# A change to a kernel

A Trainium2 kernel in raw Bass. Each change is traced through the code before it is run; then its result is given, and at the end why.

## The inputs

From the reference program:

~~~python
kernel_name = 'mk_flamingo_gated_d2_seqx_r8_3d5a85'
~~~

The reference program's inputs, by name, type and shape:

~~~text
x: float32 [4, 512, 128]
ctx_1024: float32 [4, 77, 128]
g_xattn: float32 [2]
g_ffn: float32 [2]
L0_xattn_ln_l_w: float32 [128]
L0_xattn_ln_l_b: float32 [128]
L0_xattn_ln_c_w: float32 [128]
L0_xattn_ln_c_b: float32 [128]
L0_xattn_Wq: float32 [128, 1024]
L0_xattn_Wkv: float32 [128, 2048]
L0_xattn_Wo: float32 [1024, 128]
L0_xattn_bo: float32 [128]
L0_ffn_gate_w: float32 [16, 128]
L0_ffn_gate_b: float32 [16]
L0_ffn_We1: float32 [16, 128, 64]
L0_ffn_be1: float32 [16, 64]
L0_ffn_We2: float32 [16, 64, 128]
L0_ffn_be2: float32 [16, 128]
L0_ffn_We3: float32 [16, 128, 64]
L0_ffn_be3: float32 [16, 64]
L0_ffn_ws1: float32 [128, 128]
L0_ffn_bs1: float32 [128]
L0_ffn_ws2: float32 [128, 128]
L0_ffn_bs2: float32 [128]
L0_ffn_ws3: float32 [128, 128]
L0_ffn_bs3: float32 [128]
L1_ffn_Wg: float32 [128, 8]
L1_ffn_alpha: float32 [8]
L1_ffn_ln_w: float32 [8, 128]
L1_ffn_ln_b: float32 [8, 128]
L1_ffn_fc1_w: float32 [8, 128, 512]
L1_ffn_fc1_b: float32 [8, 512]
L1_ffn_fc2_w: float32 [8, 512, 128]
L1_ffn_fc2_b: float32 [8, 128]
~~~

## The kernel

This version passes the check below. Parts that the changes do not touch are left out, as marked.

~~~python
from contextlib import ExitStack
import concourse.bass as bass
from concourse import mybir
ALU = mybir.AluOpType
ACT = mybir.ActivationFunctionType
AX = mybir.AxisListType
F32 = mybir.dt.float32
U32 = mybir.dt.uint32
F32R = mybir.dt.float32r
P = 128
B, N, D = 4, 512, 128
S = 77
W = 16
C = N // W
H, DH = 16, 64
HS = H * S
E0, F0 = 16, 64
E1, F1 = 8, 512
EPS = 1e-5
BIG = 1e30
KC = [128] * (HS // 128) + [HS % 128]
SCORE_HEADS = [6, 6, 4]
STEPS = S + C - 1
ROWW = W + 1
PADROWS = S + 2 * (C - 1)
E_HI, E_LO = 59874.14171519782, 1.670170079024566e-05
CHOICE = [(0, 32), (32, 64), (64, 92), (92, STEPS)]
R_COMB0, R_EXP1, R_L1 = 22, 6, 12
LO = 32
NROWS = 78
I_CT, I_CLT, I_K, I_V, I_WQ, I_COLS, I_A, I_BT, I_B = 0, 1, 2, 10, 18, 20, 21, 37, 53
N_PREP = I_B + 3 * B
BY_ACT = [n < I_A or n % 2 == 0 for n in range(N_PREP)]
def emptied(n):
    acts = sum(BY_ACT[:n + 1])
    return acts, n + 1 - acts
COL = {"ln_l_w": 0, "ln_l_b": 1, "bo": 2, "bs1": 3, "bs2": 4, "bs3": 5,
       "be1": 6, "be3": 14, "ln_w": 22, "ln_b": 30, "fc2_b": 38, "fc1_b": 46}
def build(nc, a, out, stage=9):
    ctx = ExitStack()
    with ctx:
        at = {}
        def sb(name, shape, dt=F32):
            at[name] = (nc.sbuf_base + 31) // 32 * 32
            return ctx.enter_context(nc.sbuf_tensor(name, shape, dt))
        def part(name, region, words, shape):
            return nc.alloc_sbuf_tensor_at(name, shape, F32R, offset=at[region] + 4 * words)
        def sem(name):
            return ctx.enter_context(nc.semaphore(name))
        X = sb("X", [P, W, D])
        Y = sb("Y", [P, W, D])
# ... lines 52 to 86 left out
        A = sb("A", [P, B, HS])
        R3 = sb("R3", [P, B * HS])
        BT = R3[:, :].rearrange("p (b n) -> p b n", b=B)
# ... lines 90 to 93 left out
        PT = R4[:, :].rearrange("p (k n) -> p k n", k=len(KC))
# ... lines 95 to 131 left out
        def rounded(name, shape):
            return sb(name + "_words", shape), part(name, name + "_words", 0, shape)
# ... lines 134 to 139 left out
        def slots(region, lo, n):
            return region[:, lo:lo + n * N].rearrange("p (s n) -> p s n", s=n)
# ... lines 142 to 171 left out
        def r3(*shape_free, parts=P):
            n = 1
            for q in shape_free:
                n *= q
            v = R3[0:parts, R3o[0]:R3o[0] + n]
            R3o[0] += n
            if len(shape_free) > 1:
                names = " ".join(f"a{k}" for k in range(len(shape_free)))
                v = v.rearrange(f"p ({names}) -> p {names}", **{f"a{k}": q for k, q in enumerate(shape_free)})
            return v
# ... lines 182 to 191 left out
        V = R4[:, STEPS * W:2 * STEPS * W].rearrange("p (t w) -> p t w", w=W)
# ... lines 193 to 209 left out
        PS = ctx.enter_context(nc.psum_tensor("PS", [P, 8, 512], F32))
        def bank(k, n=512, parts=P, lo=0):
            return PS[0:parts, k, lo:lo + n]
        Dscr = nc.dram_tensor("Dscr", [P, PADROWS * ROWW], F32, kind="Internal").ap()
        Vscr = nc.dram_tensor("Vscr", [P, STEPS * W], F32, kind="Internal").ap()
# ... lines 215 to 217 left out
        in_x, in_ctx, in_rows, in_wkv, in_wq, in_wo, in_small, in_e0, in_fc1, in_fc2 = map(sem, [
            "in_x", "in_ctx", "in_rows", "in_wkv", "in_wq", "in_wo", "in_small", "in_e0", "in_fc1", "in_fc2"])
        const0, consts, sel_ready, dve_consts = map(sem, ["const0", "consts", "sel_ready", "dve_consts"])
        ln_math, ln_var, ln_sqrt, ln_shift, ln_dve, ln_act = map(sem, [
            "ln_math", "ln_var", "ln_sqrt", "ln_shift", "ln_dve", "ln_act"])
        t_done, t_evac = map(sem, ["t_done", "t_evac"])
        prep_done, prep_act, prep_dve, misc_act, misc_dve = map(sem, [
            "prep_done", "prep_act", "prep_dve", "misc_act", "misc_dve"])
# ... lines 226 to 229 left out
        in_ln_c, ln_c_done, ln_c_out = map(sem, ["in_ln_c", "ln_c_done", "ln_c_out"])
        be2_split, choice_dve, last_choice = map(sem, ["be2_split", "choice_dve", "last_choice"])
        b1_done, b1_out, fc1_scaled = map(sem, ["b1_done", "b1_out", "fc1_scaled"])
        up0, silu0, glu0, cb0, scaled0, glu_hi_done, glu_lo_done, down0, acc0 = map(sem, [
            "up0", "silu0", "glu0", "cb0", "scaled0", "glu_hi_done", "glu_lo_done", "down0", "acc0"])
        A_hi_done, A_lo_done, lat_part = map(sem, ["A_hi_done", "A_lo_done", "lat_part"])
        w0_hi, w0_lo, x0_lo_done = map(sem, ["w0_hi", "w0_lo", "x0_lo_done"])
        fc_hi, fc_lo, x1_lo_done = map(sem, ["fc_hi", "fc_lo", "x1_lo_done"])
        aab_done, cost_mm, cost_step, cost_sqrt, sq_done = map(sem, [
            "aab_done", "cost_mm", "cost_step", "cost_sqrt", "sq_done"])
# ... lines 240 to 244 left out
        up1, gelu1, cb1, cbs1, gelu_hi_done, gelu_lo_done, down1, y1_used, acc1 = map(sem, [
            "up1", "gelu1", "cb1", "cbs1", "gelu_hi_done", "gelu_lo_done", "down1", "y1_used", "acc1"])
        stored = sem("stored")
        T_LAT, T_X1, T_E0, T_X2, T_DTW, T_G1, T_E1, T_OUT = range(8)
        block = ctx.enter_context(nc.Block())
        xv = a["x"].rearrange("b (c w) d -> (b c) w d", w=W)
        ov = out.rearrange("b (c w) d -> (b c) w d", w=W)
        N_ROWS_DMA = len(COL) + 1
        N_SMALL = 5
        N_CONSTS = 1 + 4 * B + 3
        COST_BANKS = [(0, 6), (6, 12), (12, 16)]
        B_GROUPS = [range(0, 4), range(4, 8), range(8, 10)]
        PT_BANKS = [0, 1, 7]
        COMB_BANKS = [2, 5, 6, 7]
        LN_CTX, LN_LAT, LN_E0, LN_DTW, LN_G1 = range(5)
        LN_BY_ACT = [w for w in range(W) if w % 3 == 1]
        LN_BY_DVE = [w for w in range(W) if w % 3 != 1]
        def ln_wait(eng, k, w=W - 1):
            if k == LN_LAT:
                eng.wait_ge(ln_dve, B + w + 1)
                return
            eng.wait_ge(ln_dve, B + W + len(LN_BY_DVE) * (k - LN_E0) + sum(q <= w for q in LN_BY_DVE))
            if w > 0:
                eng.wait_ge(ln_act, len(LN_BY_ACT) * (k - LN_E0) + sum(q <= w for q in LN_BY_ACT))
# ... lines 269 to 309 left out
        def _(sp):
# ... lines 311 to 360 left out
            for g in range(4):
                sp.wait_ge(t_evac, 4 * T_OUT + g + 1)
                sp.dma_start(ov[:, 4 * g:4 * g + 4, :], X[:, 4 * g:4 * g + 4, :]).then_inc(stored, 16)
            sp.wait_ge(stored, 64)
        @block.gpsimd
        def _(g):
# ... lines 367 to 403 left out
            for k in range(2):
                v = sel0_words[:, :, :].rearrange("k q (e i) -> k q e i", e=2)
                if k:
                    g.wait_ge(sel_ready, 2)
                g.affine_select(out=v, in_=v, compare_op=ALU.not_equal, fill=1.0, base=-LO * k,
                                pattern=[[-2, E0 // 2], [-1, 2], [0, F0]], channel_multiplier=1).then_inc(sel_ready, 1)
                g.affine_select(out=sel1_words[:, :, :], in_=sel1_words[:, :, :], compare_op=ALU.not_equal, fill=1.0,
                                base=-LO * k, pattern=[[-1, E1], [0, P]], channel_multiplier=1).then_inc(sel_ready, 1)
            def lat_copy(n, b, j):
                tokens = T1[:, 4 * j:4 * j + 4, bass.ds(b * C, C)]
                for into in (latb, latb_hi):
                    g.tensor_copy(into[:, j, :].rearrange("p (w c) -> p w c", c=C), tokens).then_inc(lat_part, 1)
                g.wait_ge(lat_part, 2 * n + 2)
                g.tensor_tensor(latb_lo[:, j, :], latb[:, j, :], latb_hi[:, j, :].bitcast(F32), ALU.subtract
                                ).then_inc(lat_slot, 1)
            def lat_step(n, b, j):
                g.wait_ge(score_done, 3 * (n - 3))
                lat_copy(n, b, j)
            def A_low(b):
                g.wait_ge(A_hi_done, b + 1)
                g.tensor_tensor(A_lo[:, b, :], A[:, b, :], A_hi[:, b, :].bitcast(F32), ALU.subtract).then_inc(A_lo_done, 1)
            for j in range(4):
                g.wait_ge(t_evac, 4 * T_LAT + max(j + 1, 2))
                lat_copy(j, 0, j)
            for b in range(B):
# ... lines 429 to 433 left out
            g.tensor_copy(Bs[:, :, :], Bc[:, 0, :, :]).then_inc(b_slot, 1)
            g.wait_ge(sel_ready, 4)
            for words, as_f32r in ((sel0_words, sel0), (sel1_words, sel1)):
                g.tensor_copy(as_f32r[:, :, :], words[:, :, :]).then_inc(sel_ready, 1)
            with g.Fori(0, B - 2) as b:
                lat_step(4 * b + 7, b + 1, 3)
# ... lines 440 to 445 left out
            for words, as_f32r in ((combT_words, combT), (be2_hi_words, be2_hi), (be2_lo_words, be2_lo)):
                g.tensor_copy(as_f32r[:, :], words[:, :]).then_inc(sel_ready, 1)
            g.wait_ge(pv_done, B)
            g.tensor_copy(Bs[:, :, :], Bc[:, B - 1, :, :]).then_inc(b_slot, 1)
# ... lines 450 to 452 left out
            for k in range(4):
                r = slice(4 * k, 4 * k + 4)
                g.wait_ge(t_evac, 4 * T_E0 + k + 1)
                g.tensor_tensor(x0_lo[:, r, :], T1[:, r, :], x0_hi[:, r, :].bitcast(F32), ALU.subtract).then_inc(x0_lo_done, 1)
            g.wait_ge(be2_split, 2)
            g.wait_ge(sel_ready, 9)
            g.tensor_tensor(be2_lo[0:E0, :], be2[0:E0, :], be2_hi[0:E0, :].bitcast(F32), ALU.subtract).then_inc(be2_split, 1)
            g.wait_ge(b1_done, 1)
            for e in range(E1):
# ... lines 462 to 472 left out
            for k in range(4):
                r = slice(4 * k, 4 * k + 4)
                g.wait_ge(t_evac, 4 * T_E1 + k + 1)
                g.tensor_tensor(x1_lo[:, r, :], T2[:, r, :], x1_hi[:, r, :].bitcast(F32), ALU.subtract).then_inc(x1_lo_done, 1)
        @block.vector
        def _(v):
# ... lines 479 to 484 left out
            def col(name, k=0):
                return cols[:, COL[name] + k:COL[name] + k + 1]
            m = [0]
            def ln_step(ins):
                ins.then_inc(ln_math, 1)
                m[0] += 1
            def ln_so_far():
                v.wait_ge(ln_math, m[0])
# ... lines 493 to 525 left out
            def ln_apply(src, dst, ws, i=0, parts=P):
                if ws is LN_BY_DVE:
                    v.scalar_tensor_tensor(out=lnw[:, 12, :], in0=lnw[:, 3, :], scalar=-1.0, in1=lnw[:, 10, :],
                                           op0=ALU.mult, op1=ALU.mult).then_inc(ln_shift, 1)
                for w in ws:
                    v.tensor_scalar(dst[:, w, :], src[:, w, :], lnw[0:parts, 3, w:w + 1],
                                    lnw[0:parts, 10 + i, w:w + 1], ALU.subtract, ALU.mult).then_inc(ln_dve, 1)
            ONE_NORM = [(1.0, EPS)]
            TWO_NORMS = [(1.0 + EPS, EPS * EPS)]
            def add_back(k):
                for g in range(4):
                    v.wait_ge(t_done, 4 * k + g + 1)
                    x4 = X[:, 4 * g:4 * g + 4, :]
                    v.tensor_tensor(x4, bank(g % 2).rearrange("p (w d) -> p w d", w=4), x4, ALU.add).then_inc(t_evac, 1)
            v.wait_ge(in_ctx, 16)
            ln_statistics(LN_CTX, cn[:, :, :], B, lambda w: None, ONE_NORM, S)
# ... lines 542 to 546 left out
            for g in range(4):
                v.wait_ge(t_done, 4 * T_LAT + g + 1)
                v.tensor_scalar(T1[:, 4 * g:4 * g + 4, :], bank(g % 2).rearrange("p (w n) -> p w n", w=4),
                                col("ln_l_w"), col("ln_l_b"), ALU.mult, ALU.add).then_inc(t_evac, 1)
            for n in range(I_A, N_PREP):
                if not BY_ACT[n]:
# ... lines 553 to 556 left out
            def softmax(n, j):
                e = Et[:, j, :]
                eh = e.rearrange("p (h s) -> p h s", h=H)
                v.wait_ge(exp_done, 3 * n + 3)
                v.tensor_scalar(e, e, E_HI, E_LO, ALU.min, ALU.max).then_inc(softmax_step, 1)
                v.wait_ge(softmax_step, 4 * n + 1)
                v.tensor_reduce(sums[:, 0, :], eh, AX.X, ALU.add).then_inc(softmax_step, 1)
                v.wait_ge(softmax_step, 4 * n + 2)
                v.reciprocal(sums[:, 1, :], sums[:, 0, :]).then_inc(softmax_step, 1)
                v.wait_ge(softmax_step, 4 * n + 3)
                v.tensor_tensor(eh, eh, sums[:, 1, :].unsqueeze(2).to_broadcast([P, H, S]), ALU.mult
                                ).then_inc(softmax_step, 1)
            def attention(b, last):
                softmax(4 * b + 2, 2)
                softmax(4 * b + 3, 3)
                if not last:
                    softmax(4 * b + 4, 0)
                    softmax(4 * b + 5, 1)
                v.wait_ge(pv_done, b + 2)
                v.tensor_scalar(T2[:, :, bass.ds(b * C, C)], bank(6).rearrange("p (w c) -> p w c", w=W),
                                col("bo"), tg[:, 0:1], ALU.add, ALU.mult).then_inc(pv_free, 1)
# ... lines 578 to 582 left out
            add_back(T_X1)
            ln_statistics(LN_E0, X, W, lambda w: v.wait_ge(t_evac, 4 * T_X1 + w // 4 + 1), ONE_NORM)
            ln_apply(X, Y, LN_BY_DVE)
            r = [0]
            def did(ins):
                ins.then_inc(route, 1)
                r[0] += 1
            def so_far():
                v.wait_ge(route, r[0])
            def per_token(x, n):
                return x.unsqueeze(2).to_broadcast([P, W, n])
# ... lines 594 to 608 left out
            def comb_low(layer, n):
                for g, k in enumerate(COMB_BANKS):
                    v.wait_ge(comb_hi, 4 * layer + g + 1)
                    r = slice(N * g, N * g + N)
                    v.tensor_tensor(combT[LO:LO + n, r], bank(k, parts=n), combT[0:n, r].bitcast(F32), ALU.subtract
                                    ).then_inc(comb_lo, 1)
# ... lines 615 to 666 left out
            def glu_unit(b, u):
                n = 9 * b + u
                u = u % 9
                v.wait_ge(silu0, n + 1)
                v.scalar_tensor_tensor(out=glu[:, u % 3, :], in0=bank(3 + u % 3),
                                       scalar=col("be3", u - 1) if u else col("bs3"), in1=silu[:, u % 3, :],
                                       op0=ALU.add, op1=ALU.mult).then_inc(glu0, 1)
            def block0(b, last):
                for u in range(9):
                    if u:
                        v.wait_ge(cb0, 8 * b + u)
                        v.wait_ge(glu0, 9 * b + u + 4)
                        v.tensor_tensor(glu[:, u % 3, :], glu[:, u % 3, :], bank(7), ALU.mult).then_inc(scaled0, 1)
                    if not (last and u == 8):
                        glu_unit(b, u + 1)
                    v.wait_ge(glu_hi_done, 9 * b + u + 1)
                    v.tensor_tensor(glu_lo[:, u % 3, :], glu[:, u % 3, :], glu_hi[:, u % 3, :].bitcast(F32),
                                    ALU.subtract).then_inc(glu_lo_done, 1)
# ... lines 685 to 692 left out
            v.memset(bigrow, BIG).then_inc(dtw_init, 1)
            ln_statistics(LN_DTW, X, W, lambda w: v.wait_ge(t_evac, 4 * T_X2 + w // 4 + 1), ONE_NORM)
            ln_apply(X, Y, LN_BY_DVE)
            v.wait_ge(aab_done, 1)
# ... lines 697 to 728 left out
            def running_max(n):
                vn = Vn[:, S - 1 - n, :]
                v.tensor_tensor_scan(run_max[:, n % 2, 1:1 + W], vn, vn, 0.0, ALU.max, ALU.max).then_inc(rises_step, 1)
            def rises_of(n):
                v.tensor_tensor(rises[:, n % 2, :], run_max[:, n % 2, 1:1 + W], run_max[:, n % 2, 0:W], ALU.subtract
                                ).then_inc(rises_step, 1)
# ... lines 735 to 796 left out
            def gelu_low(b, u):
                n = 32 * b + u
                v.wait_ge(gelu_hi_done, n + 1)
                v.tensor_tensor(gelu_lo[:, u % 4, :], gelu[:, u % 4, :], gelu_hi[:, u % 4, :].bitcast(F32),
                                ALU.subtract).then_inc(gelu_lo_done, 1)
            def block1(b, last):
                acc = T1[:, bass.ds(4 * b, 4), :].rearrange("p w n -> p (w n)")
                for u in range(3, 35):
                    if not (last and u > 31):
                        gelu_low(b, u)
                    e, step = (u - 4) // 4, u % 4
                    n = E1 * b + e
                    if last and u > 31 and u < 34:
                        block_out(u - 32)
                    if u > 3 and step == 0:
                        v.wait_ge(cb1, n + 1)
                        v.tensor_copy(cbs[:, e % 2, :], bank(6 + e % 2)).then_inc(cbs1, 1)
                    if u > 3 and step == 1:
                        v.wait_ge(cbs1, n + 1)
                        v.wait_ge(down1, 4 * n + 8)
                        v.scalar_tensor_tensor(out=yt[:, e % 2, :] if e else acc, in0=bank(4 + e % 2),
                                               scalar=col("fc2_b", e), in1=cbs[:, e % 2, :],
                                               op0=ALU.add, op1=ALU.mult).then_inc(y1_used, 1)
                    if step == 2 and e:
                        v.wait_ge(y1_used, n + 3)
                        if e > 1:
                            v.wait_ge(acc1, 7 * b + e - 1)
                        v.tensor_tensor(acc, acc, yt[:, e % 2, :], ALU.add).then_inc(acc1, 1)
            def block_out(g):
                v.wait_ge(t_done, 4 * T_OUT + g + 1)
                x4 = X[:, 4 * g:4 * g + 4, :]
                v.scalar_tensor_tensor(out=x4, in0=bank(g).rearrange("p (w d) -> p w d", w=4), scalar=tg[:, 3:4],
                                       in1=x4, op0=ALU.mult, op1=ALU.add).then_inc(t_evac, 1)
            for u in range(3):
                gelu_low(0, u)
# ... lines 832 to 837 left out
        def _(s):
# ... lines 839 to 843 left out
            def col(name, k=0):
                return cols[:, COL[name] + k:COL[name] + k + 1]
            s.wait_ge(const0, 3)
            brought = []
            def bring(function):
                k = len(brought)
                brought.append(function)
                s.activation(unused[:, k:k + 1], eps_col[:, :], function)
            def ln_root(k, f=1, n=W, parts=P):
                s.wait_ge(ln_var, k + 1)
                s.activation(lnw[0:parts, 8:8 + f, 0:n], lnw[0:parts, 6:6 + f, 0:n], ACT.Sqrt).then_inc(ln_sqrt, 1)
            def ln_apply(k, src, dst):
                s.wait_ge(ln_shift, k - LN_LAT)
                for w in LN_BY_ACT:
                    s.activation(dst[:, w, :], src[:, w, :], ACT.Identity, bias=lnw[:, 12, w:w + 1],
                                 scale=lnw[:, 10, w:w + 1]).then_inc(ln_act, 1)
# ... lines 860 to 887 left out
            def exps(n, jj):
                s.wait_ge(pt_done, 3 * n + 3)
                h0 = 0
                for k, nh in enumerate(SCORE_HEADS):
                    s.wait_ge(score_done, 3 * n + k + 1)
                    s.activation(Et[:, jj % 4, h0 * S:(h0 + nh) * S], bank(2 + (3 * jj + k) % 4, nh * S), ACT.Exp,
                                 scale=DH ** -0.5).then_inc(exp_done, 1)
                    h0 += nh
            def weights_out(n, b, j):
                for g in range(3):
                    s.wait_ge(pt_done, 12 + 3 * n + g + 1)
                    if j == 0 and g == 0:
                        s.wait_ge(pv_done, b + 1)
                    k0 = 4 * g
                    src = PS[:, PT_BANKS[g], :].rearrange("p (k n) -> p k n", k=4)
                    if g < 2:
                        s.activation(PT[:, k0:k0 + 4, P * j:P * j + P], src, ACT.Copy).then_inc(pt_free, 1)
                    else:
                        s.activation(PT[:, 8, P * j:P * j + P], src[:, 0, :], ACT.Copy)
                        s.activation(PT[0:KC[9], 9, P * j:P * j + P], src[0:KC[9], 1, :], ACT.Copy).then_inc(pt_free, 1)
            exps(0, 0)
            exps(1, 1)
            def attention(b, last):
                for j in range(4):
                    if not (last and j > 1):
                        exps(4 * b + j + 2, j + 2)
                    weights_out(4 * b + j, b, j)
# ... lines 915 to 917 left out
            def t_copy(k, dst):
                for g in range(4):
                    s.wait_ge(t_done, 4 * k + g + 1)
                    s.activation(dst[:, 4 * g:4 * g + 4, :], bank(g % 2).rearrange("p (w n) -> p w n", w=4),
                                 ACT.Copy).then_inc(t_evac, 1)
            s.wait_ge(in_e0, 16 * 8)
            for w, w_hi, _ in SPLIT0:
                s.activation(w_hi, w, ACT.Copy).then_inc(w0_hi, 1)
            s.wait_ge(sel_ready, 9)
            for k in (0, LO):
                s.activation(be2_hi[k:k + E0, :], be2[k:k + E0, :], ACT.Copy).then_inc(be2_split, 1)
            bring(ACT.Sqrt)
            ln_root(LN_E0)
            ln_apply(LN_E0, X, Y)
            def t_copy_split(k, full, high):
                for g in range(4):
                    s.wait_ge(t_done, 4 * k + g + 1)
                    src = bank(g % 2).rearrange("p (w n) -> p w n", w=4)
                    s.activation(full[:, 4 * g:4 * g + 4, :], src, ACT.Copy)
                    s.activation(high[:, 4 * g:4 * g + 4, :], src, ACT.Copy).then_inc(t_evac, 1)
            def comb_high(layer, n):
                for g, k in enumerate(COMB_BANKS):
                    s.wait_ge(combT_done, 4 * layer + g + 1)
                    s.activation(combT[0:n, N * g:N * g + N], bank(k, parts=n), ACT.Copy).then_inc(comb_hi, 1)
            s.wait_ge(b_slot, B)
            t_copy_split(T_E0, T1, x0_hi)
            bring(ACT.Exp)
            s.wait_ge(route, 2)
# ... lines 946 to 948 left out
            def silu_unit(b, u):
                s.wait_ge(up0, 9 * b + u + 1)
                u = u % 9
                s.activation(silu[:, u % 3, :], bank(u % 3), ACT.Silu,
                             bias=col("be1", u - 1) if u else col("bs1")).then_inc(silu0, 1)
            def glu_high(b, u):
                n = 9 * b + u
                if u % 9:
                    s.wait_ge(scaled0, 8 * b + u)
                else:
                    s.wait_ge(glu0, n + 4)
                s.wait_ge(down0, n + 1)
                s.activation(glu_hi[:, u % 3, :], glu[:, u % 3, :], ACT.Copy).then_inc(glu_hi_done, 1)
            def block0(b, last):
                for u in range(1, 9):
                    if not (last and u == 8):
                        silu_unit(b, u + 1)
                    glu_high(b, u)
                if not last:
                    silu_unit(b, 10)
                s.wait_ge(down0, 9 * b + 12)
                s.activation(T2[:, bass.ds(4 * b, 4), :], bank(6).rearrange("p (w n) -> p w n", w=4), ACT.Identity,
                             bias=bs2g[:, :], scale=tg[:, 2:3]).then_inc(acc0, 1)
                if not last:
                    glu_high(b, 9)
            s.wait_ge(misc_dve, 1)
            silu_unit(0, 0)
            silu_unit(0, 1)
            glu_high(0, 0)
            with s.Fori(0, B - 1) as b:
                block0(b, False)
            block0(B - 1, True)
            bring(ACT.Sqrt)
            ln_root(LN_DTW)
            ln_apply(LN_DTW, X, Y)
            t_copy(T_DTW, T1)
            ln_wait(s, LN_DTW)
            s.activation(Y2[:, :, :], Y[:, :, :], ACT.Square).then_inc(sq_done, 1)
            s.wait_ge(cost_step, 7)
            s.activation(Dt[:, :, 0:W], Dt[:, :, 0:W], ACT.Sqrt).then_inc(cost_sqrt, 1)
            for e in range(E1):
                s.wait_ge(fc1_scaled, e + 1)
                s.activation(fc1_hi[:, e, :], fc1[:, e, :], ACT.Copy).then_inc(fc_hi, 1)
            s.wait_ge(in_fc2, 16)
            s.wait_ge(choice, len(CHOICE) - 1)
            s.wait_ge(last_choice, 1)
            for e in range(E1):
                s.activation(fc2_hi[:, e, :, :], fc2[:, e, :, :], ACT.Copy).then_inc(fc_hi, 1)
            for b in range(B):
                s.wait_ge(vcol_out, 3)
                s.activation(away[:, b, :], jrow[:, :], ACT.Abs, bias=span[:, 0, b:b + 1]).then_inc(away_done, 1)
            bring(ACT.Sqrt)
            ln_root(LN_G1, 2)
            ln_apply(LN_G1, X, Y)
            t_copy(T_G1, T1)
            t_copy_split(T_E1, T2, x1_hi)
            bring(ACT.Exp)
            s.wait_ge(route, R_COMB0 + R_EXP1)
            s.activation(small[:, 1, :], small[:, 0, :], ACT.Exp).then_inc(route_exp, 1)
            bring(ACT.Gelu_apprx_tanh)
            comb_high(1, E1)
            def gelu_unit(b, u):
                n = 32 * b + u
                s.wait_ge(up1, n + 1)
                s.wait_ge(gelu_lo_done, n + 1)
                s.activation(gelu[:, u % 4, :], bank(u % 4), ACT.Gelu_apprx_tanh, bias=b1c[:, u:u + 1]).then_inc(gelu1, 1)
            def gelu_high(b, u):
                n = 32 * b + u
                s.wait_ge(gelu1, n + 5)
                s.wait_ge(down1, n + 1)
                s.activation(gelu_hi[:, u % 4, :], gelu[:, u % 4, :], ACT.Copy).then_inc(gelu_hi_done, 1)
            s.wait_ge(b1_out, 1)
            with s.Fori(0, B) as b:
                for u in range(32):
                    gelu_unit(b, u)
                    gelu_high(b, u)
        @block.tensor
        def _(pe):
            pe.sem_inc(pt_done, 12)
            pe.sem_inc(pv_done, 1)
            pe.sem_inc(down0, 3)
            pe.sem_inc(down1, 4)
            def t_set(k, src, ready, after=None):
                for g in range(4):
                    n = 4 * k + g
                    if n > 1:
                        pe.wait_ge(t_evac, n - 1)
                    for w in range(4 * g, 4 * g + 4):
                        ready(w)
                        ins = pe.transpose(bank(g % 2, P, lo=P * (w % 4)), src[:, w, :], ident[:, :])
                    ins.then_inc(t_done, 1)
                    if after and g:
                        after(g - 1)
                if after:
                    after(3)
            def warm(n, k=7):
                for _ in range(n):
                    pe.matmul(bank(k, P), ident[:, :], ident[:, :], start=True, stop=True)
            def normed(k):
                return lambda w: ln_wait(pe, k, w)
            def logits(k, weights, n):
                def group(g):
                    pe.wait_ge(t_evac, 4 * k + g + 1)
                    for w in range(4 * g, 4 * g + 4):
                        ins = pe.matmul(bank(7, n, lo=n * w), T1[:, w, :], weights, start=True, stop=True)
                    if g == 3:
                        ins.then_inc(logits_done, 1)
                return group
            def transpose_comb(n):
                for g, k in enumerate(COMB_BANKS):
                    for q in range(4):
                        ins = pe.transpose(bank(k, P, n, P * q), comb[:, 4 * g + q, 0:n], ident[:, :])
                    ins.then_inc(combT_done, 1)
            def item(n):
                if n >= 4:
                    q = emptied(n - 4)
                    pe.wait_ge(prep_act if BY_ACT[n - 4] else prep_dve, q[0] if BY_ACT[n - 4] else q[1])
                return 2 + n % 4
            def have(n):
                q = emptied(n)
                pe.wait_ge(prep_act, q[0])
                if q[1]:
                    pe.wait_ge(prep_dve, q[1])
            pe.wait_ge(consts, 1)
            warm(14)
            pe.wait_ge(in_ctx, 16)
            for b in range(B):
                ins = pe.transpose(bank(2, S, lo=S * b), cn[:, b, :], ident[0:S, 0:S])
            ins.then_inc(prep_done, 1)
            pe.wait_ge(in_ln_c, 32)
            pe.transpose(bank(6, 2), ln_c_rows[:, :], ident[0:2, 0:2]).then_inc(ln_c_done, 1)
            pe.wait_ge(ln_dve, B)
            for b in range(B):
                ins = pe.transpose(bank(3, S, lo=S * b), cln[:, b, :], ident[0:S, 0:S])
            ins.then_inc(prep_done, 1)
            pe.wait_ge(in_wkv, 16)
            have(I_CLT)
            for q in range(16):
                k = item(I_K + q)
                pe.matmul(bank(k, B * S), wkv[:, P * q:P * q + P], clT, start=True, stop=True).then_inc(prep_done, 1)
            pe.wait_ge(in_wq, 16)
            for g in range(2):
                k = item(I_WQ + g)
                for q in range(4):
                    ins = pe.transpose(bank(k, P, lo=P * q), wq[:, P * (4 * g + q):P * (4 * g + q + 1)], ident[:, :])
                ins.then_inc(prep_done, 1)
            pe.wait_ge(in_rows, 16 * N_ROWS_DMA)
            k = item(I_COLS)
            pe.transpose(bank(k, NROWS), rows[:, :], ident[0:NROWS, 0:NROWS])
            pe.transpose(bank(k, E0, lo=NROWS), gate_rows[:, :], ident[0:E0, 0:E0]).then_inc(prep_done, 1)
            t_set(T_LAT, Y, normed(LN_LAT))
            have(I_COLS)
            for h in range(H):
                k = item(I_A + h)
                r = slice(DH * (h % 2), DH * (h % 2) + DH)
                pe.matmul(bank(k, B * S), wqT[r, P * (h // 2):P * (h // 2) + P], kT[r, h // 2, :],
                          start=True, stop=True).then_inc(prep_done, 1)
            pe.wait_ge(in_wo, 16)
            have(I_A - 1)
            for h in range(H):
                k = item(I_BT + h)
                r = slice(DH * (h % 2), DH * (h % 2) + DH)
                pe.matmul(bank(k, B * S), wo[r, h // 2, :], vT[r, h // 2, :], start=True, stop=True).then_inc(prep_done, 1)
            have(I_B - 1)
            pe.wait_ge(const0, 12)
            for b in range(B):
                for g, ks in enumerate(B_GROUPS):
                    k = item(I_B + 3 * b + g)
                    for q in ks:
                        ins = pe.transpose(bank(k, P, KC[q], P * (q % 4)), BT[:, b, P * q:P * q + KC[q]], ident[:, :])
                    ins.then_inc(prep_done, 1)
            have(N_PREP - 1)
            def split_product(dst, w_hi, w_lo, x_hi, x_lo, start=True, stop=True, before_last=None):
                pe.matmul(dst, w_lo, x_hi, start=start, stop=False)
                pe.matmul(dst, w_hi, x_lo, start=False, stop=False)
                if before_last is not None:
                    pe.wait_ge(*before_last)
                return pe.matmul(dst, w_hi, x_hi, start=False, stop=stop)
            def scores(n, b, jj):
                pe.wait_ge(lat_slot, n + 1)
                h0 = 0
                for k, nh in enumerate(SCORE_HEADS):
                    m = 3 * jj + k
                    if jj >= 3:
                        pe.wait_ge(exp_done, 3 * n + k - 3)
                    elif m >= 4:
                        pe.wait_ge(exp_done, m - 3)
                    a_hi, a_lo = (q[:, bass.ds(b, 1), h0 * S:(h0 + nh) * S].rearrange("p b n -> p (b n)")
                                  for q in (A_hi, A_lo))
                    split_product(bank(2 + m % 4, nh * S), latb_hi[:, jj % 4, :], latb_lo[:, jj % 4, :], a_hi, a_lo
                                  ).then_inc(score_done, 1)
                    h0 += nh
            def transpose_weights(n, j):
                pe.wait_ge(softmax_step, 4 * n + 4)
                for g, ks in enumerate(B_GROUPS):
                    pe.wait_ge(pt_free, 3 * n + g + 1)
                    for q in ks:
                        ins = pe.transpose(bank(PT_BANKS[g], P, KC[q], P * (q % 4)),
                                           Et[:, j, P * q:P * q + KC[q]], ident[:, :])
                    ins.then_inc(pt_done, 1)
            def attention(b, last):
                for j in range(4):
                    transpose_weights(4 * b + j, j)
                    if not (last and j > 0):
                        scores(4 * b + j + 3, b if j < 1 else b + 1, j + 3)
                pe.wait_ge(b_slot, b + 1)
                pe.wait_ge(pv_free, b + 1)
                pe.wait_ge(pt_free, 3 + 3 * (4 * b + 3) + 3)
                for q, kc in enumerate(KC):
                    ins = pe.matmul(bank(6), Bs[0:kc, q, :], PT[0:kc, q, :], start=(q == 0), stop=(q == len(KC) - 1))
                ins.then_inc(pv_done, 1)
            pe.wait_ge(t_evac, 4 * T_LAT + 4)
            pe.wait_ge(A_lo_done, B)
            for n in range(3):
                scores(n, 0, n)
            with pe.Fori(0, B - 1) as b:
                attention(b, False)
            attention(B - 1, True)
            pe.wait_ge(pv_free, 1 + B)
            t_set(T_X1, T2, lambda w: None)
            warm(24)
            t_set(T_E0, Y, normed(LN_E0), logits(T_E0, cols[:, NROWS:NROWS + E0], E0))
            pe.wait_ge(sel_ready, 9)
            pe.wait_ge(be2_split, 3)
            def up_unit0(b, u, before_last=None):
                n = 9 * b + u
                if u > 8:
                    b, u = b + 1, u - 9
                x_hi, x_lo = (q[:, bass.ds(4 * b, 4), :].rearrange("p w n -> p (w n)") for q in (x0_hi, x0_lo))
                pe.wait_ge(glu0, n + 1)
                w1_hi, w1_lo, w3_hi, w3_lo = (
                    (q[:, 2 * u - 2:2 * u, :].rearrange("p e i -> p (e i)") if u else shared[:, :])
                    for q, shared in ((we1_hi, ws1_hi), (we1_lo, ws1_lo), (we3_hi, ws3_hi), (we3_lo, ws3_lo)))
                split_product(bank(3 + u % 3), w3_hi, w3_lo, x_hi, x_lo)
                split_product(bank(u % 3), w1_hi, w1_lo, x_hi, x_lo, before_last=before_last).then_inc(up0, 1)
            def block0(b, last):
                cols_b = bass.ds(b * N, N)
                for u in range(9):
                    free = (acc0, b + 1) if u == 0 else (scaled0, 8 * b + u)
                    if not (last and u > 6):
                        up_unit0(b, u + 2, free)
                    if u == 0:
                        pe.matmul(bank(6), be2_lo[:, :], combT[:, cols_b], start=True, stop=False)
                        pe.matmul(bank(6), be2_hi[:, :], combT[:, cols_b], start=False, stop=False)
                    if u < 8 and not (last and u > 6):
                        pe.matmul(bank(7), sel0[:, u, :], combT[:, cols_b], start=True, stop=True).then_inc(cb0, 1)
                    pe.wait_ge(glu_lo_done, 9 * b + u + 1)
                    split_product(bank(6), *((we2_hi[:, u - 1, :], we2_lo[:, u - 1, :]) if u else (ws2_hi[:, :], ws2_lo[:, :])),
                                  glu_hi[:, u % 3, :], glu_lo[:, u % 3, :], start=False, stop=(u == 8)).then_inc(down0, 1)
                    if last and u == 7:
                        pe.matmul(bank(7), sel0[:, u, :], combT[:, cols_b], start=True, stop=True).then_inc(cb0, 1)
            pe.wait_ge(w0_lo, len(SPLIT0))
            pe.wait_ge(x0_lo_done, 4)
            up_unit0(0, 0)
            up_unit0(0, 1)
            warm(28, 2)
            pe.wait_ge(route, R_COMB0)
            transpose_comb(E0)
            pe.wait_ge(comb_lo, 4)
            with pe.Fori(0, B - 1) as b:
                block0(b, False)
            block0(B - 1, True)
            pe.wait_ge(acc0, 1 + B)
            t_set(T_X2, T2, lambda w: None)
            warm(20)
            pe.wait_ge(misc_act, 2)
            for b in range(B):
                ins = pe.matmul(PS[C * b:C * b + C, 5, 0:S], ones[:, :], csq[:, b, :], start=True, stop=True)
            ins.then_inc(aab_done, 1)
            t_set(T_DTW, Y, normed(LN_DTW))
            pe.wait_ge(t_evac, 4 * T_DTW + 4)
            for k, (lo, hi) in enumerate(COST_BANKS):
                for w in range(lo, hi):
                    for b in range(B):
                        ins = pe.matmul(PS[C * b:C * b + C, 2 + k, S * (w - lo):S * (w - lo) + S],
                                        T1[:, w, C * b:C * b + C], cT[:, b, :], start=True, stop=True)
                ins.then_inc(cost_mm, 1)
            pe.wait_ge(in_fc1, 16)
            for e in range(E1):
                for f in range(4):
                    ins = pe.matmul(bank(7, 1, lo=4 * e + f), fc1[:, e, P * f:P * f + P],
                                    cols[:, COL["ln_b"] + e:COL["ln_b"] + e + 1], start=True, stop=True)
            ins.then_inc(b1_done, 1)
            pe.wait_ge(back, 2 * (S - 9))
            warm(14)
            pe.wait_ge(back, 2 * S)
            pe.wait_ge(dve_consts, 2)
            pe.transpose(bank(2, P, S), vals[:, 0:S], ident[:, :])
            pe.transpose(bank(2, P, S, P), vals[:, 1:S + 1], ident[:, :]).then_inc(vcol_done, 1)
            for b in range(B):
                pe.wait_ge(mask_done, b + 1)
                for w in range(W):
                    mask = Mb[:, b, :].rearrange("p (c w) -> p c w", w=W)[:, :, w]
                    ins = pe.matmul(PS[C * b:C * b + C, 3 + w // 4, P * (w % 4):P * (w % 4) + P], mask, cn[:, b, :],
                                    start=True, stop=True)
                    if b == B - 1 and w % 4 == 3:
                        ins.then_inc(al_done, 1)
            warm(24)
            t_set(T_G1, Y, normed(LN_G1), logits(T_G1, wg1[:, :], E1))
            t_set(T_E1, Y2, lambda w: pe.wait_ge(ln_dve, B + W + 3 * len(LN_BY_DVE) + w + 1))
            pe.wait_ge(fc_lo, 2 * E1)
            pe.wait_ge(x1_lo_done, 4)
            def up_unit1(b, u, before_last=None):
                n = 32 * b + u
                if u > 31:
                    b, u = b + 1, u - 32
                e, f = u // 4, slice(P * (u % 4), P * (u % 4) + P)
                x_hi, x_lo = (q[:, bass.ds(4 * b, 4), :].rearrange("p w n -> p (w n)") for q in (x1_hi, x1_lo))
                pe.wait_ge(gelu1, n + 1)
                split_product(bank(u % 4), fc1_hi[:, e, f], fc1_lo[:, e, f], x_hi, x_lo, before_last=before_last
                              ).then_inc(up1, 1)
            def transpose_out(g):
                pe.wait_ge(gelu1, 32 * B + g + 1)
                for w in range(4 * g, 4 * g + 4):
                    ins = pe.transpose(bank(g, P, lo=P * (w % 4)), T1[:, w, :], ident[:, :])
                ins.then_inc(t_done, 1)
            def block1(b, last):
                for u in range(32):
                    e, f = u // 4, u % 4
                    if last and u > 29:
                        transpose_out(u - 30)
                    free = (y1_used, E1 * b + e + 1) if f == 0 else None
                    if not (last and u > 29):
                        up_unit1(b, u + 2, free)
                    if f == 0:
                        pe.matmul(bank(6 + e % 2), sel1[:, e, :], combT[:, bass.ds(b * N, N)],
                                  start=True, stop=True).then_inc(cb1, 1)
                    pe.wait_ge(gelu_lo_done, 32 * b + u + 5)
                    split_product(bank(4 + e % 2), fc2_hi[:, e, f, :], fc2_lo[:, e, f, :], gelu_hi[:, f, :],
                                  gelu_lo[:, f, :], start=(f == 0), stop=(f == 3)).then_inc(down1, 1)
            up_unit1(0, 0)
            up_unit1(0, 1)
            warm(20, 2)
            pe.wait_ge(route, R_COMB0 + R_L1)
            transpose_comb(E1)
            pe.wait_ge(comb_lo, 8)
            with pe.Fori(0, B - 1) as b:
                block1(b, False)
            block1(B - 1, True)
            transpose_out(2)
            pe.wait_ge(acc1, 7 * B)
            transpose_out(3)
_INS = ["x", "ctx_1024", "g_xattn", "g_ffn",
        "L0_xattn_ln_l_w", "L0_xattn_ln_l_b", "L0_xattn_ln_c_w", "L0_xattn_ln_c_b", "L0_xattn_Wq", "L0_xattn_Wkv",
        "L0_xattn_Wo", "L0_xattn_bo", "L0_ffn_gate_w", "L0_ffn_gate_b", "L0_ffn_We1", "L0_ffn_be1", "L0_ffn_We2",
        "L0_ffn_be2", "L0_ffn_We3", "L0_ffn_be3", "L0_ffn_ws1", "L0_ffn_bs1", "L0_ffn_ws2", "L0_ffn_bs2",
        "L0_ffn_ws3", "L0_ffn_bs3", "L1_ffn_Wg", "L1_ffn_alpha", "L1_ffn_ln_w", "L1_ffn_ln_b", "L1_ffn_fc1_w",
        "L1_ffn_fc1_b", "L1_ffn_fc2_w", "L1_ffn_fc2_b"]
def kernel(**inputs):
    import numpy as _np
    import concourse.bacc as _bacc
    from concourse import mybir as _mybir
    from concourse.bass_utils import run_bass_kernel_spmd as _run
    nc = _bacc.Bacc("TRN2", target_bir_lowering=False, num_devices=1)
    arrays, args = {}, {}
    for name in _INS:
        v = _np.ascontiguousarray(inputs[name])
        arrays[f"in_{name}"] = v
        args[name] = nc.dram_tensor(f"in_{name}", v.shape, _mybir.dt.from_np(v.dtype), kind="ExternalInput").ap()
    out = nc.dram_tensor("out_0", (B, N, D), F32, kind="ExternalOutput").ap()
    build(nc, args, out)
    r = _run(nc, [arrays], core_ids=[0])
    return r.results[0]["out_0"]
~~~

## The check

Each version is built for the chip and then run in the instruction-level simulator with its race detector on. The run must end, and the outputs must be finite and agree with the reference within bounds. A version can fail by a data race, a semaphore race, a deadlock, NaN or inf, wrong values, a read of memory that it has not written, or a refusal by the build. The simulator fills memory that was never written with NaN and refuses most reads of bytes that still belong to an earlier tile.

## Change 1, to the kernel above

~~~diff
--- before.py
+++ after.py
@@ -1168,8 +1168,6 @@
             t_set(T_X1, T2, lambda w: None)
             warm(24)
             t_set(T_E0, Y, normed(LN_E0), logits(T_E0, cols[:, NROWS:NROWS + E0], E0))
-            pe.wait_ge(sel_ready, 9)
-            pe.wait_ge(be2_split, 3)
             def up_unit0(b, u, before_last=None):
                 n = 9 * b + u
                 if u > 8:
@@ -1198,13 +1196,18 @@
                     if last and u == 7:
                         pe.matmul(bank(7), sel0[:, u, :], combT[:, cols_b], start=True, stop=True).then_inc(cb0, 1)
             pe.wait_ge(w0_lo, len(SPLIT0))
-            pe.wait_ge(x0_lo_done, 4)
+            pe.wait_ge(x0_lo_done, 1)
+            pe.wait_ge(t_evac, 4 * T_E0 + 3)
             up_unit0(0, 0)
+            pe.wait_ge(t_evac, 4 * T_E0 + 4)
             up_unit0(0, 1)
-            warm(28, 2)
+            warm(32, 2)
             pe.wait_ge(route, R_COMB0)
+            pe.wait_ge(sel_ready, 9)
             transpose_comb(E0)
             pe.wait_ge(comb_lo, 4)
+            pe.wait_ge(x0_lo_done, 4)
+            pe.wait_ge(be2_split, 3)
             with pe.Fori(0, B - 1) as b:
                 block0(b, False)
             block0(B - 1, True)
@@ -1247,7 +1250,7 @@
             t_set(T_G1, Y, normed(LN_G1), logits(T_G1, wg1[:, :], E1))
             t_set(T_E1, Y2, lambda w: pe.wait_ge(ln_dve, B + W + 3 * len(LN_BY_DVE) + w + 1))
             pe.wait_ge(fc_lo, 2 * E1)
-            pe.wait_ge(x1_lo_done, 4)
+            pe.wait_ge(x1_lo_done, 1)
             def up_unit1(b, u, before_last=None):
                 n = 32 * b + u
                 if u > 31:
@@ -1276,12 +1279,14 @@
                     pe.wait_ge(gelu_lo_done, 32 * b + u + 5)
                     split_product(bank(4 + e % 2), fc2_hi[:, e, f, :], fc2_lo[:, e, f, :], gelu_hi[:, f, :],
                                   gelu_lo[:, f, :], start=(f == 0), stop=(f == 3)).then_inc(down1, 1)
+            pe.wait_ge(t_evac, 4 * T_E1 + 3)
             up_unit1(0, 0)
+            pe.wait_ge(t_evac, 4 * T_E1 + 4)
             up_unit1(0, 1)
-            warm(20, 2)
             pe.wait_ge(route, R_COMB0 + R_L1)
             transpose_comb(E1)
             pe.wait_ge(comb_lo, 8)
+            pe.wait_ge(x1_lo_done, 4)
             with pe.Fori(0, B - 1) as b:
                 block1(b, False)
             block1(B - 1, True)
~~~

### Trace

1. The diff, hunk by hunk.
 - The PE waits `sel_ready, 9` and `be2_split, 3` leave the place after `t_set(T_E0, ...)`.
 - Layer 0 start: `x0_lo_done` 4 becomes 1. `t_evac` waits of `4*T_E0+3` and `+4` surround the first two up units (banks 3, 0, then 4, 1). `warm` goes from 28 to 32 on bank 2. `sel_ready` 9 now precedes `transpose_comb(E0)`. `x0_lo_done` 4 and `be2_split` 3 precede the loop.
 - Layer 1: `x1_lo_done` 4 becomes 1.
 - Layer 1 start: `t_evac` waits of `4*T_E1+3` and `+4` are added, `warm(20, 2)` is removed, and `x1_lo_done` 4 precedes the loop.

2. Which rows do the early units read? `up_unit0(0, 0)` and `(0, 1)` take `q[:, bass.ds(4 * b, 4), :]` with b=0, so rows 0..3 of `x0_hi` and `x0_lo`. GpSimd writes rows 0..3 of `x0_lo` at k=0 after `t_evac >= 4*T_E0+1`, and that instruction carries the first `x0_lo_done`. Only GpSimd is printed incrementing it. `x0_hi` rows 0..3 carry t_evac 9 (T_E0=2, so 8+1). Rows 4..15, still being written, are disjoint bytes.

3. When are rows 4..7 first read? In `block0(0)`, u=7 calls `up_unit0(0, 9)`, which becomes b=1, u=0. The loop begins after `x0_lo_done` 4. The middle block b=1 reads rows 8..11 at its end; the last block skips u>6. All are covered.

4. Are PSUM banks 0 and 1 empty? `t_set` writes `bank(g % 2)`: g=0,2 in bank 0 and g=1,3 in bank 1. Unit 0 writes banks 3 and 0. t_evac 11 means g=0,1,2 were copied, so bank 0 is released. Unit 1 writes banks 4 and 1 after t_evac 12, when g=3 is copied. In T_E0 the `logits` group(3) already waits for 12 on the same engine. The increment sits on the second ACT copy, the `high` one; the first copy is earlier in ACT's strict FIFO.

5. T_E1 has no `after`, so its waits carry the weight. T_E1=6 gives 27 before unit 0 and 28 before unit 1. Unit 0 writes only `bank(0)`; ACT may still be reading bank 1 for g=3, a different bank. Unit 1 writes `bank(1)` after 28. Could another increment supply 27? T_OUT increments need later `t_done` from PE, so they cannot.

6. Who needs `sel_ready` 9? It counts four selects, two sel copies and three zeroed words (`combT`, `be2_hi`, `be2_lo`), all on GpSimd. The first readers are the `be2_*`, `sel0` and `combT` matmuls in `block0`. The up units read none of them. The wait stands before `transpose_comb(E0)`, hence before the loop, and ACT's `comb_high` follows its own `s.wait_ge(sel_ready, 9)`. `be2_split` 3 is waited for before `be2_lo` is first read.

7. Can the moved waits deadlock? GpSimd's x0_lo steps need t_evac 9..12, supplied by ACT from transposes already issued. Its `be2_lo` step needs `be2_split` 2 from ACT and `sel_ready` 9 from itself. None needs `combT_done` or a later PE instruction. ACT issues `comb_high` after `t_copy_split`, so its wait on `combT_done` does not withhold these. In layer 1, x1_lo needs t_evac 25..28, likewise from already issued transposes, and no printed line there needs the block loop.

8. Does removing `warm(20, 2)` lose anything? Its results in bank 2 are read by no printed line. `transpose_comb(E1)` rewrites 8 partitions of banks 2, 5, 6, 7 before `comb_high(1, E1)` reads those 8. Unit 2 later begins bank 2 with `start=True`. The four added layer 0 warm matmuls write bank 2, whose attention readers finished before T_X1; PE order keeps them before the transposes there.

9. Which orders did `x*_lo_done >= 4` carry to others through `up0` and `up1`? ACT may now write `silu` or `gelu`, and DVE `glu`, while GpSimd still reads T1 or T2 rows 4..15. These are races only if those buffers share bytes with T1, T2 or the hi or lo buffers. Their `slots(...)` placements are left out, so no overlap can be shown. The printed accumulators are safe: `T2` in block0 needs `down0` 12, and `T1` in block1 needs `down1` 8, both reached only after the count-4 waits.

10. Weights remain guarded: `w0_lo` with `len(SPLIT0)` and `fc_lo` with `2 * E1` still precede the first units.

11. Weighing: no printed line yields a fault. The riskiest access is `up_unit1(0, 0)` overwriting bank 0 after T_E1, closed by `pe.wait_ge(t_evac, 4 * T_E1 + 3)`. The residue is hidden aliasing of silu, glu or gelu slots with T1 or T2, which would be a data race. The forecast is a pass.

Verdict before the run: it passes the check (chance of passing: 80 in 100).

### Result

The version passed the check.

## Why change 1 passed

A near version failed with a data race:

~~~text
PsumBankConflict: PSUM bank conflict (core 0): PE WRITE(PS) and the earlier Activation READ(PS) both use PSUM bank 0, partitions 0-31, and nothing orders them: the earlier instruction is Activation instruction #328 and engine PE is only synchronized with Activation instructions through #326.
Prior Instruction I-3458 : ACT Activation out=[dt.float32r@x1_hi_77_set+1024:[[2048, 128], [1, 512]]] in=[dt.float32@PS_set:[[4096, 128], [1, 512]], 0, 1, 0] func=ActivationFunctionType.Copy  update:S[t_evac]++1
[cut]
~~~

From that version to this one:

~~~diff
--- before.py
+++ after.py
@@ -1198,5 +1198,7 @@
             pe.wait_ge(w0_lo, len(SPLIT0))
             pe.wait_ge(x0_lo_done, 1)
+            pe.wait_ge(t_evac, 4 * T_E0 + 3)
             up_unit0(0, 0)
+            pe.wait_ge(t_evac, 4 * T_E0 + 4)
             up_unit0(0, 1)
             warm(32, 2)
@@ -1278,5 +1280,7 @@
                     split_product(bank(4 + e % 2), fc2_hi[:, e, f, :], fc2_lo[:, e, f, :], gelu_hi[:, f, :],
                                   gelu_lo[:, f, :], start=(f == 0), stop=(f == 3)).then_inc(down1, 1)
+            pe.wait_ge(t_evac, 4 * T_E1 + 3)
             up_unit1(0, 0)
+            pe.wait_ge(t_evac, 4 * T_E1 + 4)
             up_unit1(0, 1)
             pe.wait_ge(route, R_COMB0 + R_L1)
~~~

The riskiest place is the layer 1 start. `t_set(T_E1, ...)` has no `after`. Its last internal wait, at g=3, is n=27, so `t_evac >= 26`, which covers g=0 and g=1. Lowering `x1_lo_done` from 4 to 1 adds only the evidence of count 25. Bank 0 is used again by g=2, whose evacuation posts 27, and `up_unit1(0, 0)` writes `bank(0)`. The line `pe.wait_ge(t_evac, 4 * T_E1 + 3)` closes this; the wait for 28 closes bank 1 for `up_unit1(0, 1)`.

The near version lacks these lines. Its message names an ACT Copy into `x1_hi` at offset 1024, which is g=2 (512 words per group), reading bank 0. ACT #328 is that copy and #326 is g=1's second one. The PE writer is likely the first matmul of `up_unit1(0, 0)`.

Before the change, `x1_lo_done, 4` protected both banks, because GpSimd's fourth step follows `t_evac` 28. In layer 0, `logits` group(3) already waits for 12, so the two added waits there are redundant. The rule, from the message and the PSUM skill page: two engines need ordering on one bank and quadrant.

On a chip. No chip run of this version is shown, and a pass in the simulator leaves that open.

The trace in hindsight. The forecast was right. Step 5 decided it: 27 before bank 0 and 28 before bank 1, with no `after` in T_E1. Recounted, T_E1=6 gives both numbers, and step 4's remark that group(3) waits for 12 also holds. Step 6 says "The first readers are the `be2_*`, `sel0` and `combT` matmuls"; `be2_hi` is read earlier by GpSimd's `be2_lo` subtraction and `combT` by `comb_low` on DVE. Both follow their own chain, so its conclusion stands. Its "three zeroed words" rests on left-out lines. Step 9 left open whether silu, glu or gelu slots share bytes with T1 or T2; the pass shows no race reported there, the placement itself remaining unprinted.

To carry over. When a PE wait on a downstream count is lowered for an early start, recount which PSUM bank evacuations the old count implied, and compare them with the last evacuation the transposing loop itself waits for.
